# A change to a kernel

A Trainium2 kernel in raw Bass. Each change is traced through the code before it is run; then its result is given, and at the end why.

## The inputs

From the reference program:

~~~python
kernel_name = 'mk_gnn_ffn_d1_gnn_r8_a689a7'
~~~

The reference program's inputs, by name, type and shape:

~~~text
x: float32 [6250, 256]
src: int32 [100000]
dst: int32 [100000]
edge_attr_64: float32 [100000, 64]
edge_weight: float32 [100000]
L0_gnn_Wq: float32 [256, 256]
L0_gnn_bq: float32 [256]
L0_gnn_Wk: float32 [256, 256]
L0_gnn_bk: float32 [256]
L0_gnn_Wv: float32 [256, 256]
L0_gnn_bv: float32 [256]
L0_gnn_We: float32 [64, 32]
L0_gnn_be: float32 [32]
L0_gnn_Wo: float32 [256, 256]
L0_gnn_bo: float32 [256]
L0_gnn_ln1_g: float32 [256]
L0_gnn_ln1_b: float32 [256]
L0_gnn_ln2_g: float32 [256]
L0_gnn_ln2_b: float32 [256]
L0_gnn_W1: float32 [256, 1024]
L0_gnn_b1: float32 [1024]
L0_gnn_W2: float32 [1024, 256]
L0_gnn_b2: float32 [256]
L0_gnn_alpha: float32 [1]
L0_gnn_beta: float32 [1]
L0_ffn_Wg: float32 [256, 8]
L0_ffn_bg: float32 [8]
L0_ffn_W1: float32 [8, 256, 512]
L0_ffn_b1: float32 [8, 512]
L0_ffn_W2: float32 [8, 512, 256]
L0_ffn_b2: float32 [8, 256]
~~~

## The kernel

This version passes the check below. Parts that the changes do not touch are left out, as marked.

~~~python
import concourse.bass as bass
from concourse import mybir
from contextlib import ExitStack
fp32 = mybir.dt.float32
bf16 = mybir.dt.bfloat16
i32 = mybir.dt.int32
u32 = mybir.dt.uint32
ALU = mybir.AluOpType
ACT = mybir.ActivationFunctionType
AX = mybir.AxisListType
P = 128
NODES, D, HEADS, DH = 6250, 256, 8, 32
EDGES, ED = 100000, 64
FF, EXPERTS, EH = 1024, 8, 512
EPS = 1e-5
STATS_UNROLL = 10
KC = D // P
WINDOWS = 50
# ... lines 19 to 31 left out
OUT_WINDOWS = TOKEN_WINDOWS + 2
TILES = (2 * TOKEN_WINDOWS * P + EXPERTS * (2 * P - 1)) // (2 * P) * 2
PAIRS = (2 * TOKEN_WINDOWS * P + EXPERTS * (2 * P - 1)) // (2 * P)
# ... lines 35 to 38 left out
class Tools:
    def __init__(self, nc, ctx):
        self.nc, self.ctx = nc, ctx
    def sb(self, name, shape, dt=fp32):
        return self.ctx.enter_context(self.nc.sbuf_tensor(name, shape, dt))
    def ps(self, name, shape, dt=fp32):
        return self.ctx.enter_context(self.nc.psum_tensor(name, shape, dt))
    def sem(self, name):
        return self.ctx.enter_context(self.nc.semaphore(name))
def setup_phase(nc, g, a):
    with ExitStack() as ctx:
# ... lines 50 to 80 left out
        tp = [t.ps(f"tp_s{u}", [P, 512]) for u in range(2)]
        loaded, consts, chain = t.sem("su_loaded"), t.sem("su_consts"), t.sem("su_chain")
        gathered, rows_out, rows_in = t.sem("su_gathered"), t.sem("su_rows_out"), t.sem("su_rows_in")
        tiles_known, laid, turned, evac = t.sem("su_tiles"), t.sem("su_laid"), t.sem("su_turned"), t.sem("su_evac")
        keys_out, x_in, stats = t.sem("su_keys_out"), t.sem("su_x_in"), t.sem("su_stats")
        block = ctx.enter_context(nc.Block())
# ... lines 87 to 132 left out
        def _(dve):
            count = [0]
            def link(ins):
                count[0] += 1
                ins.then_inc(chain, 1)
                dve.wait_ge(chain, count[0])
# ... lines 139 to 203 left out
        def _(pe):
            pe.wait_ge(counted, 1)
            nc.tensor.matmul(count_ps[:, 0:TABLE_WINDOWS], ones_p[:], each, start=True, stop=True).then_inc(counts_in, 1)
            pe.wait_ge(laid, 1)
            for c in range(SCOLS):
                if c >= 2:
                    pe.wait_ge(evac, c - 1)
                for n, rows in enumerate((key_g, srcf_g, ew_g)):
                    nc.tensor.transpose(tp[c % 2][:, n * P:(n + 1) * P], rows[:, c, :], g.ident[:]).then_inc(turned, 1)
def variances(nc, link, st, tmp, var_ready):
    me, ve, mo, vo = st[:, :, 1], st[:, :, 2], st[:, :, 4], st[:, :, 5]
    s, d, v = tmp[:, 0, :], tmp[:, 1, :], tmp[:, 2, :]
    link(nc.vector.tensor_tensor(s, me, mo, ALU.add))
    link(nc.vector.tensor_tensor(d, me, mo, ALU.subtract))
    link(nc.vector.tensor_tensor(v, ve, vo, ALU.add))
    link(nc.vector.tensor_scalar(v, v, 1.0 / D, EPS, ALU.mult, ALU.add))
    link(nc.vector.tensor_tensor(d, d, d, ALU.mult))
    nc.vector.scalar_tensor_tensor(v, d, 0.25, v, ALU.mult, ALU.add).then_inc(var_ready, 1)
def scales(nc, link, tmp, mv, mv_ready):
    link(nc.vector.reciprocal(mv[:, 0, :], tmp[:, 2, :]))
    nc.vector.scalar_tensor_tensor(mv[:, 1, :], tmp[:, 0, :], -0.5, mv[:, 0, :],
                                   ALU.mult, ALU.mult).then_inc(mv_ready, 1)
def node_phase(nc, g, a):
    HALF = WINDOWS // 2
    with ExitStack() as ctx:
        t = Tools(nc, ctx)
        xs, st = g.xs, g.st
        tmp = t.sb("tmp", [P, 4, WINDOWS])
# ... lines 232 to 234 left out
        xn = t.sb("xn", [P, 2, D])
        xT = t.sb("xT", [P, 2, KC, P])
        kv = g.spare[:, 0:4 * D].rearrange("p (u c) -> p u c", u=2)
        tp = [t.ps(f"tp_a{u}", [P, 512]) for u in range(2)]
        qk_ps = [t.ps(f"qk_ps{u}", [P, 512]) for u in range(2)]
        v_ps = [t.ps(f"v_ps{u}", [P, 512]) for u in range(2)]
        w_in, chain = t.sem("na_w_in"), t.sem("na_chain")
        var_ready, root_ready, mv_ready = t.sem("na_var"), t.sem("na_root"), t.sem("na_mv")
        xn_ready = t.sem("na_xn")
        xn_turned, xT_ready, qkv_taken = t.sem("na_turned"), t.sem("na_xT"), t.sem("na_taken")
        qkv_ready, zeroed = t.sem("na_qkv"), t.sem("na_zeroed")
        kv_out = [t.sem("na_kv_out0"), t.sem("na_kv_out1")]
        block = ctx.enter_context(nc.Block())
# ... lines 248 to 265 left out
        def _(pool):
            nc.gpsimd.memset(g.q[:, WINDOWS:, :], 0.0).then_inc(zeroed, 1)
            pool.wait_ge(zeroed, 1)
        @block.vector
        def _(dve):
            count = [0]
            def link(ins):
                count[0] += 1
                ins.then_inc(chain, 1)
                dve.wait_ge(chain, count[0])
# ... lines 276 to 306 left out
            def trip(i, last_trip):
                for u in range(2):
                    w = i * 2 + u
                    if not (last_trip and u):
                        gain(w + 1, u + 1)
                    dve.wait_ge(qkv_ready, w + 3)
                    nc.vector.tensor_tensor(g.q[:, bass.ds(w, 1), :].rearrange("p o d -> p (o d)"), qk_ps[u][:, 0:D],
                                            bqkv[:, 0:D], ALU.add)
                    dve.wait_ge(kv_out[u], i * 16 + 16)
                    nc.vector.tensor_tensor(kv[:, u, 0:D], qk_ps[u][:, D:2 * D], bqkv[:, D:2 * D], ALU.add)
                    nc.vector.tensor_tensor(kv[:, u, D:2 * D], v_ps[u][:, 0:D], bqkv[:, 2 * D:3 * D],
                                            ALU.add).then_inc(qkv_taken, 1)
# ... lines 319 to 325 left out
        def _(act):
# ... lines 327 to 331 left out
            def norm(w, u):
                act.wait_ge(xn_turned, w + 1)
                nc.scalar.activation(xn[:, u:u + 1, :], xs[:, bass.ds(w, 1), :], ACT.Identity,
                                     bias=g.mv1[:, 1, bass.ds(w, 1)],
                                     scale=g.mv1[:, 0, bass.ds(w, 1)]).then_inc(xn_ready, 1)
            def trip(i, last_trip):
                for u in range(2):
                    w = i * 2 + u
                    if not last_trip:
                        norm(w + 2, u)
# ... lines 342 to 347 left out
        def _(pe):
            def turn(w, u):
                pe.wait_ge(xn_ready, w + 1)
                pe.wait_ge(xT_ready, w + 1)
                for c in range(KC):
                    last = nc.tensor.transpose(tp[u % 2][:, c * P:(c + 1) * P], xn[:, u % 2, c * P:(c + 1) * P], g.ident[:])
                last.then_inc(xn_turned, 1)
            def trip(i, last_trip):
# ... lines 356 to 379 left out
def gather_rows(nc, pool, table, rows, rows_in, staged, stage, carried):
    with pool.Fori(0, TRIPS) as i:
        for p in range(BODY):
            pool.wait_ge(staged, i * BODY + p + 1)
            pool.sem_inc(carried, 1)
# ... lines 385 to 391 left out
    _, values = nc.values_load_multi_w_load_instructions(
        row[0:1, bass.ds(first, count)], engines=[engine], min_val=0, max_val=most,
        skip_runtime_bounds_check_because="each row is worked out on the chip within these bounds, whatever the data is")
    return values
def score_phase(nc, g, a):
    with ExitStack() as ctx:
# ... lines 398 to 421 left out
        staged, w_in = t.sem("sc_staged"), t.sem("sc_w_in")
        block = ctx.enter_context(nc.Block())
# ... lines 424 to 427 left out
        def _(sp):
            def load_edges(n, p):
                sp.wait_ge(ef_free, n + 1)
                sp.dma_start(rel_row[:, p:p + 1, :], rel_units[:, bass.ds(n, 1), :]).then_inc(rel_in[p], 16)
                tiles = values_of(nc, g.tile_row, mybir.EngineType.SP, n * UNIT, UNIT, EDGE_TILES - 1)
                for s, tile in enumerate(tiles):
                    rows = slice(s % 2 * ED, (s % 2 + 1) * ED)
                    sp.dma_start(ef[rows, p, s // 2, :],
                                 ef_t[bass.ds(tile, 1), :, :].rearrange("o d e -> (o d) e")).then_inc(ef_in[p], 16)
            sp.wait_ge(cleared, 2)
            for s in range(2):
                sp.dma_start(we[s * ED:(s + 1) * ED, s * DH:(s + 1) * DH], a.We).then_inc(w_in, 16)
# ... lines 440 to 448 left out
        def _(pool):
# ... lines 450 to 455 left out
            with pool.Fori(0, TRIPS) as i:
                for p in range(BODY):
# ... lines 458 to 461 left out
                    pool.sem_inc(g.carried, 1)
# ... lines 463 to 467 left out
        def _(dve):
            dve.sem_inc(k_free, BODY)
            for p in range(BODY):
                dve.sem_inc(v_out[p], 16)
            dve.sem_inc(ep_used, 2)
            dve.sem_inc(q_used, 2)
# ... lines 474 to 490 left out
            def trip(i, last_trip):
                for p in range(BODY):
                    n = i * BODY + p
                    more = not (last_trip and p == BODY - 1)
                    if more:
                        add_edges(i, n + 1, p + 1)
                    sum_heads(n, p)
                    if more:
                        times_q(n + 1, p + 1)
# ... lines 500 to 511 left out
        def _(act):
            def select(n, slot):
                act.wait_ge(spread, n + 1)
                nc.scalar.activation(far[:, slot % 2, :], spread_ps[slot % 2][:], ACT.Abs,
                                     bias=minus_p[:]).then_inc(far_ready, 1)
                act.wait_ge(far_ready, n + 3)
                act.wait_ge(q_ready, n + 1)
                nc.scalar.activation(onehotT[:, slot % 2, :, :].rearrange("p s m -> p (s m)"), far[:, slot % 2, :],
                                     ACT.Relu, bias=one_p[:], scale=-1.0).then_inc(hot_ready, 1)
            def stage_rows(n, slot):
                act.wait_ge(ep_used, n - BODY + 3)
                nc.scalar.copy(stage[:, slot % BODY, :], g.src[:, bass.ds(n * UNIT, UNIT)]).then_inc(staged, 1)
# ... lines 524 to 527 left out
            def trip(i, last_trip):
                for p in range(BODY):
                    n = i * BODY + p
                    store_values(i, n, p)
                    if not last_trip:
                        stage_rows(n + BODY, p)
                    if not (last_trip and p == BODY - 1):
                        select(n + 1, p + 1)
# ... lines 536 to 548 left out
        def _(pe):
# ... lines 550 to 561 left out
            def trip(i, last_trip):
# ... lines 563 to 577 left out
            pe.sem_inc(ef_free, BODY)
            pe.sem_inc(far_ready, 2)
            pe.sem_inc(q_ready, 2)
# ... lines 581 to 589 left out
            pe.wait_ge(w_in, 32)
# ... lines 591 to 596 left out
def softmax_phase(nc, g, a):
    with ExitStack() as ctx:
# ... lines 599 to 610 left out
        gap_ready, chain = t.sem("mx_gap"), t.sem("mx_chain")
        weighted, turned, taken = t.sem("mx_weighted"), t.sem("mx_turned"), t.sem("mx_taken")
# ... lines 613 to 615 left out
        block = ctx.enter_context(nc.Block())
# ... lines 617 to 622 left out
        def _(dve):
            count = [0]
            def link(ins):
                count[0] += 1
                ins.then_inc(chain, 1)
                dve.wait_ge(chain, count[0])
# ... lines 629 to 634 left out
            for b in range(BATCHES):
                dve.wait_ge(turned, b + 1)
                nc.vector.tensor_copy(sT_flat[:, b * 512:(b + 1) * 512], tps[b % 2][:]).then_inc(taken, 1)
            dve.wait_ge(taken, BATCHES)
            def sweep(turn, gaps, data, out, last, step):
# ... lines 640 to 643 left out
                dve.wait_ge(row_ready, turn + 1)
                ps = row_ps[0:1, 0:2 * P].rearrange("o (n c h) -> o n h c", n=2, h=HEADS)
# ... lines 646 to 658 left out
                dve.wait_ge(carry_ready, turn + 1)
# ... lines 660 to 676 left out
        def _(act):
            act.wait_ge(ends_ready, 1)
            act.dma_start(gap[0:P - HEADS, CHUNK:CHUNK + 1], gap[HEADS:P, 0:1]).then_inc(gap_ready, 16)
            for b in range(BATCHES):
                if b == 0:
                    act.wait_ge(max_ready, 1)
                nc.scalar.activation(sT_flat[:, b * 512:(b + 1) * 512], sT_flat[:, b * 512:(b + 1) * 512],
                                     ACT.Exp).then_inc(exp_ready, 1)
        @block.tensor
        def _(pe):
            pe.wait_ge(weighted, CHUNKS)
            for b in range(BATCHES):
# ... lines 689 to 692 left out
                last.then_inc(turned, 1)
            for turn in range(2):
                pe.wait_ge(ends_ready, turn + 1)
# ... lines 696 to 698 left out
                pe.wait_ge(shift_ready, turn + 1)
# ... lines 700 to 707 left out
def gather_phase(nc, g, a):
    RING = 4
    LAPS = GROUPS // RING
    with ExitStack() as ctx:
# ... lines 712 to 723 left out
        block = ctx.enter_context(nc.Block())
# ... lines 725 to 728 left out
        def _(sp):
            with sp.Fori(0, LAPS) as i:
                for r in range(RING):
                    j = i * RING + r
                    base = base_of(mybir.EngineType.SP, j)
                    sp.wait_ge(summed, j + 1)
                    sp.dma_start(v[:, r, :, 0:D], v_steps[:, bass.ds(base, UNIT), :]).then_inc(v_in[r], 16)
        @block.scalar
        def _(act):
            act.wait_ge(cleared, 2)
            with act.Fori(0, LAPS) as i:
                for r in range(RING):
                    j = i * RING + r
                    act.wait_ge(placed, j + 1)
                    for s in range(UNIT):
                        nc.scalar.activation(far[:, r % 2, s, :], g.iota_row[:], ACT.Abs, bias=place[:, r, s:s + 1],
                                             scale=-1.0).then_inc(far_ready, 1)
                    act.wait_ge(summed, j + 1)
                    act.wait_ge(far_ready, (j + 1 + RING) * UNIT)
                    nc.scalar.activation(onehot[:, r, :, :], far[:, r % 2, :, :], ACT.Relu,
                                         bias=one_p[:], scale=-1.0).then_inc(selected, 1)
        @block.gpsimd
        def _(pool):
            nc.gpsimd.memset(one_p[:], 1.0).then_inc(cleared, 1)
            pool.sem_inc(far_ready, RING * UNIT)
            with pool.Fori(0, LAPS) as i:
                for r in range(RING):
                    j = i * RING + r
                    base = base_of(mybir.EngineType.Pool, j)
                    pool.wait_ge(far_ready, (j + 1) * UNIT)
                    nc.gpsimd.tensor_tensor(place[:, r, :], g.rel[:, bass.ds(base, UNIT)],
                                            bcast(g.first_key[:, bass.ds(j, 1)], [P, UNIT]), ALU.subtract).then_inc(placed, 1)
                    pool.wait_ge(summed, j + 1)
                    nc.gpsimd.tensor_copy(v[:, r, :, D:ACC], g.scores[:, bass.ds(base, UNIT), :]).then_inc(exp_in, 1)
        @block.vector
        def _(dve):
# ... lines 765 to 782 left out
            nc.vector.memset(g.acc[:], 0.0).then_inc(cleared, 1)
            dve.sem_inc(added, RING)
# ... lines 785 to 791 left out
        def _(pe):
            pe.sem_inc(summed, RING)
            with pe.Fori(0, LAPS) as i:
                for r in range(RING):
                    j = i * RING + r
                    pe.wait_ge(selected, j + 1)
                    pe.wait_ge(weighted, j + 1)
                    pe.wait_ge(added, j + 1)
                    for s in range(UNIT):
                        last = nc.tensor.matmul(sum_ps[r][:, 0:ACC], onehot[:, r, s, :], v[:, r, s, :],
                                                start=(s == 0), stop=(s == UNIT - 1))
                    last.then_inc(summed, 1)
def attention_out_phase(nc, g, a):
    PAIRS_W = WINDOWS // 2
    with ExitStack() as ctx:
# ... lines 807 to 813 left out
        st, tmp = t.sb("st_o", [P, WINDOWS, 6]), t.sb("tmp_o", [P, 3, WINDOWS])
        tp = [t.ps(f"tp_o{u}", [P, 512]) for u in range(2)]
        ps = [t.ps(f"ps_o{u}", [P, 512]) for u in range(2)]
        w_in, x_in = t.sem("ao_w_in"), [t.sem("ao_x_in0"), t.sem("ao_x_in1")]
        chain, attn_ready, turned, attnT_ready = t.sem("ao_chain"), t.sem("ao_attn"), t.sem("ao_turned"), t.sem("ao_attnT")
        bo_ready, with_bo = t.sem("ao_bo"), t.sem("ao_with_bo")
        h0_ready, proj_ready, x1_ready, stats = t.sem("ao_h0"), t.sem("ao_proj"), t.sem("ao_x1"), t.sem("ao_stats")
        ffn_in = t.sem("ao_ffn_in")
        var_ready, root_ready, mv_ready = t.sem("ao_var"), t.sem("ao_root"), t.sem("ao_mv")
        block = ctx.enter_context(nc.Block())
        x_w = a.x.rearrange("(w p) d -> p w d", p=P)
        def pairs(eng, step, tail):
            trips = (PAIRS_W - tail) // 2
            with eng.Fori(0, trips) as i:
# ... lines 828 to 832 left out
        def _(sp):
            def load(n, u, i, more):
                sp.wait_ge(h0_ready, n + 1)
                sp.dma_start(xs[:, u, :, :], x_w[:, bass.ds(n * 2, 2), :]).then_inc(x_in[u], 16)
            sp.dma_start(wo[:], a.Wo.rearrange("(c p) n -> p c n", p=P)).then_inc(w_in, 16)
            sp.dma_start(bo[:, 0, :], bcast(a.bo, [P, D])).then_inc(w_in, 16)
            sp.dma_start(alpha[:], bcast(a.alpha, [P, 1])).then_inc(w_in, 16)
            sp.sem_inc(h0_ready, 2)
            w1, w2, b1, b2, beta, gain, bias = g.ffn_weights
            sp.dma_start(w1[:], a.W1.rearrange("(c p) n -> p c n", p=P)).then_inc(ffn_in, 16)
            sp.dma_start(w2[:], a.W2.rearrange("(c p) n -> p c n", p=P)).then_inc(ffn_in, 16)
            with nc.allow_non_contiguous_dma(reason="short vectors"):
                for into, vector in ((b1, a.b1), (gain, a.ln2_g), (bias, a.ln2_b)):
# ... lines 846 to 853 stand in the diff
                pool.wait_ge(h0_ready, n + 3)
                nc.gpsimd.tensor_tensor(h0[:, u, :, :], h0[:, u, :, :], bcast(bo[:], [P, 2, D]), ALU.add).then_inc(with_bo, 1)
            pool.wait_ge(bo_ready, 1)
            pairs(pool, add_bias, 0)
        @block.vector
        def _(dve):
            count = [0]
            def link(ins):
                count[0] += 1
                ins.then_inc(chain, 1)
                dve.wait_ge(chain, count[0])
            def divide(n, u):
                heads = [P, 2, HEADS, DH]
                o = g.acc[:, bass.ds(n * 2, 2), 0:D].rearrange("p s (h d) -> p s h d", d=DH)
                nc.vector.tensor_tensor(attn[:, u, :, :].rearrange("p s (h d) -> p s h d", d=DH), o,
                                        bcast(rs[:, bass.ds(n * 2, 2), :][:, :, :, None], heads),
                                        ALU.mult).then_inc(attn_ready, 1)
            def finish(n, u, i, more):
                if more:
                    dve.wait_ge(turned, n + 1)
# ... lines 874 to 879 left out
                for s in range(2):
                    nc.vector.bn_stats(st[:, bass.ds(n * 2 + s, 1), :], g.acc[:, bass.ds(n * 2 + s, 1), 0:D]).then_inc(stats, 1)
            dve.sem_inc(x1_ready, 2)
            dve.wait_ge(w_in, 48)
# ... lines 884 to 889 left out
            dve.wait_ge(stats, WINDOWS)
            variances(nc, link, st, tmp, var_ready)
            dve.wait_ge(root_ready, 1)
            scales(nc, link, tmp, g.mv1, mv_ready)
            dve.wait_ge(mv_ready, 1)
        @block.scalar
        def _(act):
            def take_turned(n, u):
                act.wait_ge(turned, n + 1)
                nc.scalar.copy(attnT[:, u, :, :].rearrange("p s d -> p (s d)"), tp[u][:]).then_inc(attnT_ready, 1)
            def normed_x(n, u, i, more):
# ... lines 901 to 904 left out
                for s in range(2):
                    w = n * 2 + s
                    last = nc.scalar.activation(h0[:, u, s, :], xs[:, u, s, :], ACT.Identity, bias=g.mv0[:, 1, bass.ds(w, 1)],
                                                scale=g.mv0[:, 0, bass.ds(w, 1)])
# ... lines 909 to 911 left out
            act.wait_ge(var_ready, 1)
            nc.scalar.activation(tmp[:, 2, :], tmp[:, 2, :], ACT.Sqrt).then_inc(root_ready, 1)
        @block.tensor
        def _(pe):
            def turn(n, u):
                pe.wait_ge(attn_ready, n + 1)
                for s in range(2):
                    for c in range(KC):
                        cols = slice(c * P, (c + 1) * P)
                        last = nc.tensor.transpose(tp[u][:, s * D + c * P:s * D + (c + 1) * P], attn[:, u, s, cols], g.ident[:])
                last.then_inc(turned, 1)
            def project(n, u, i, more):
# ... lines 924 to 927 left out
                for s in range(2):
                    for c in range(KC):
                        last = nc.tensor.matmul(ps[u][:, s * D:(s + 1) * D], attnT[:, u, s, c * P:(c + 1) * P], wo[:, c, :],
                                                start=(c == 0), stop=(c == KC - 1))
                last.then_inc(proj_ready, 1)
            pe.wait_ge(w_in, 48)
            turn(0, 0)
            pairs(pe, project, 1)
def ffn_weights(t):
    FC = FF // P
    return (t.sb("w1_f", [P, KC, FF]), t.sb("w2_f", [P, FC, D]), t.sb("b1_f", [P, FC]), t.sb("b2_f", [P, D]),
            t.sb("beta", [P, 1]), t.sb("gain_f", [P, KC]), t.sb("bias_f", [P, KC]))
def ffn_phase(nc, g, a):
    HALF = WINDOWS // 2
    FC = FF // P
    HR = 4
    with ExitStack() as ctx:
# ... lines 945 to 947 left out
        xn = t.sb("xn_f", [P, 2, D])
        xT = t.sb("xT_f", [P, KC, 2 * P])
# ... lines 950 to 978 stand in the diff
                    last = nc.vector.tensor_scalar(xn[:, s:s + 1, :], g.acc[:, bass.ds(w, 1), 0:D],
                                                   g.mv1[:, 0, bass.ds(w, 1)], g.mv1[:, 1, bass.ds(w, 1)], ALU.mult, ALU.add)
                last.then_inc(xn_ready, 1)
            def gain(n):
                dve.wait_ge(turned, n + 1)
                for c in range(KC):
# ... lines 985 to 995 stand in the diff
                dve.wait_ge(part_ready, i * 2 + 4)
                x1 = g.acc[:, bass.ds(i * 2, 2), 0:D]
                nc.vector.scalar_tensor_tensor(x1, part[:], beta[:], x1, ALU.mult, ALU.add).then_inc(x2_ready, 1)
# ... lines 999 to 1029 stand in the diff
                pe.wait_ge(xn_ready, n + 1)
                for c in range(KC):
                    for s in range(2):
# ... lines 1033 to 1039 stand in the diff
                    for c in range(KC):
                        last = nc.tensor.matmul(h_ps[f % HR][:, 0:2 * P], w1[:, c, f * P:(f + 1) * P], xT[:, c, :],
                                                start=(c == 0), stop=(c == KC - 1))
# ... lines 1043 to 1048 stand in the diff
                        if s == 0 and f % HR == 0:
                            pe.wait_ge(h_act, i * FC + f + 2 * HR)
# ... lines 1051 to 1073 stand in the diff
        total, rank = t.sb("total", [P, EXPERTS, SLOTS_W]), t.sb("rank", [P, EXPERTS, SLOTS_W])
        ran = t.sb("ran", [P, EXPERTS, SLOTS_W])
        ones = t.sb("ones_r", [P, EXPERTS * SLOTS_W])
        before = t.sb("before", [P, P])
        iota_p = t.sb("iota_p_r", [P, 1])
        ends, starts, pairs, pair_ends = (t.sb(name, [P, EXPERTS]) for name in ("ends_r", "starts_r", "pairs_r", "pair_ends"))
        pairs_i = t.sb("pairs_i", [P, EXPERTS], i32)
# ... lines 1081 to 1083 left out
        SETS = SLOTS_W // SET
        tile_i = t.sb("tile_i_r", [P, SLOTS_W], i32)
        tile_f, lane_f = t.sb("tile_f_r", [P, SLOTS_W]), t.sb("lane_f_r", [P, SLOTS_W])
# ... lines 1087 to 1108 stand in the diff
            sp.dma_start(g.w2[:].rearrange("p e c n -> p (e c) n"),
                         a.E2.rearrange("e (c p) n -> p (e c) n", p=P)).then_inc(weights_in, 16)
            with nc.allow_non_contiguous_dma(reason="short vectors"):
                sp.dma_start(g.b1[:], a.eb1.rearrange("e (c p) -> p e c", p=P)).then_inc(weights_in, 16)
            sp.dma_start(g.b2[:].rearrange("p e d -> p (e d)"), bcast(a.eb2, [P, EXPERTS * D])).then_inc(weights_in, 16)
# ... lines 1114 to 1128 stand in the diff
        @block.gpsimd
        def _(pool):
            nc.gpsimd.iota(iota_p[:], [[0, 1]], base=0, channel_multiplier=1,
                           allow_small_or_imprecise_dtypes=True).then_inc(consts, 1)
            nc.gpsimd.memset(ones[:], 1.0).then_inc(consts, 1)
            nc.gpsimd.iota(token[:].rearrange("p (w k) -> p w k", k=2), [[P, W], [0, 2]], base=1, channel_multiplier=1,
                           allow_small_or_imprecise_dtypes=True).then_inc(consts, 1)
# ... lines 1136 to 1158 stand in the diff
            def link(ins):
# ... lines 1160 to 1183 stand in the diff
            by_expert = [P, W, EXPERTS]
            experts = bcast(g.iota_row[:, None, 0:EXPERTS], by_expert)
            link(nc.vector.tensor_tensor(scores, scores, bcast(bg[:, None, :], by_expert), ALU.add))
            for k in range(2):
                link(nc.vector.tensor_reduce(out=best[:], in_=scores, op=ALU.max, axis=AX.X))
                link(nc.vector.tensor_tensor(work[:], scores, bcast(best[:, :, None], by_expert), ALU.is_equal))
                link(nc.vector.scalar_tensor_tensor(work[:], work[:], -float(EXPERTS), experts, ALU.mult, ALU.add))
                link(nc.vector.tensor_reduce(out=chosen[:], in_=work[:], op=ALU.min, axis=AX.X))
                link(nc.vector.scalar_tensor_tensor(work[:], experts, -float(EXPERTS), bcast(chosen[:, :, None], by_expert),
# ... lines 1193 to 1235 left out
            for e in range(EXPERTS):
                link(nc.vector.scalar_tensor_tensor(of_pair[:], g.iota_row[0:1, 0:PAIRS], pair_ends[0:1, e:e + 1],
                                                    of_pair[:], ALU.is_ge, ALU.add))
            link(nc.vector.tensor_scalar(of_pair[:], of_pair[:], float(EXPERTS - 1), None, ALU.min))
            link(nc.vector.tensor_copy(g.expert_row[:], of_pair[:]))
            dve.wait_ge(tokens_sum, SETS)
            sums = token_ps[:, 0:TILES]
            link(nc.vector.scalar_tensor_tensor(spare_row[:], sums, 0.0, spare_row[:], ALU.is_equal, ALU.mult))
            link(nc.vector.scalar_tensor_tensor(spare_row[:], sums, -1.0, spare_row[:], ALU.add, ALU.add))
# ... lines 1245 to 1274 stand in the diff
                for n, weights in enumerate((ones[:, 0:P], before[:])):
                    nc.tensor.matmul(count_ps[2 * h + n][:, 0:HALF_E * SLOTS_W], weights, slots,
                                     start=True, stop=True).then_inc(counted, 1)
            for n in range(SETS):
                pe.wait_ge(hot_tile, n + 1)
                for k in range(SET):
                    pe.wait_ge(hot_lane, n * SET + k + 1)
                    last = nc.tensor.matmul(token_ps[:, 0:TILES], in_lane[:, n % 2, k, :], in_tile[:, n % 2, k, :],
                                            start=(n + k == 0), stop=(n == SETS - 1 and k == SET - 1))
                last.then_inc(tokens_sum, 1)
def expert_phase(nc, g, a):
    HC = EH // P
    RING = 4
    LAST = PAIRS - 1
    with ExitStack() as ctx:
        t = Tools(nc, ctx)
        x = t.sb("x_m", [P, RING, 2, D])
        xT = t.sb("xT_m", [P, 2, KC, 2 * P])
# ... lines 1293 to 1295 left out
        tp = [t.ps(f"tp_m{u}", [P, 512]) for u in range(2)]
        h_ps = [t.ps(f"h_ps_m{f}", [P, 512]) for f in range(HC)]
        y_ps = [t.ps(f"y_ps_m{u}", [P, 512]) for u in range(2)]
        x_in = [t.sem(f"mo_x_in{r}") for r in range(RING)]
        turned, fed, h_ready, h_act = t.sem("mo_turned"), t.sem("mo_fed"), t.sem("mo_h"), t.sem("mo_hact")
        y_ready, res_ready, added, left = t.sem("mo_y"), t.sem("mo_res"), t.sem("mo_added"), t.sem("mo_left")
        block = ctx.enter_context(nc.Block())
# ... lines 1303 to 1305 left out
        def _(pool):
            def gather(n):
                r = n % RING
                if n >= RING:
                    pool.wait_ge(turned, n - RING + 1)
                pool.sem_inc(g.carried, 1)
# ... lines 1312 to 1316 left out
            def add(n):
                if n >= 1:
                    pool.wait_ge(added, n * 32)
                    pool.sem_inc(left, 1)
                pool.wait_ge(res_ready, n + 3)
                pool.sem_inc(g.carried, 1)
# ... lines 1323 to 1327 left out
            pool.sem_inc(left, 2)
# ... lines 1329 to 1336 left out
        def _(dve):
            def feed(n, u, expert):
                dve.wait_ge(turned, n + 1)
                dve.wait_ge(h_ready, n * HC + 1)
                nc.vector.tensor_copy(xT[:, u, :, :].rearrange("p c n -> p (c n)"), tp[u][:])
                nc.vector.tensor_copy(w1[:, u:u + 1, :], g.w1[:, bass.ds(expert, 1), :]).then_inc(fed, 1)
            def take(n, u, expert):
                dve.wait_ge(y_ready, n + 3)
                dve.wait_ge(left, n + 1)
                nc.vector.tensor_tensor(res[:, u, :, :], y_ps[u][:].rearrange("p (s d) -> p s d", s=2),
                                        bcast(g.b2[:, bass.ds(expert, 1), :], [P, 2, D]), ALU.add).then_inc(res_ready, 1)
            dve.sem_inc(fed, 2)
            dve.sem_inc(res_ready, 2)
# ... lines 1350 to 1361 left out
        def _(act):
            def hidden(n, u):
                expert = expert_of(mybir.EngineType.Activation, n)
                act.wait_ge(y_ready, n + 1)
                for f in range(HC):
                    act.wait_ge(h_ready, (n + 2) * HC + f + 1)
                    nc.scalar.activation(hT[:, u, f, :], h_ps[f][:, 0:2 * P], ACT.Gelu,
                                         bias=g.b1[:, bass.ds(expert, 1), f]).then_inc(h_act, 1)
            act.sem_inc(h_act, HC)
            with act.Fori(0, PAIRS // 2) as i:
                for u in range(2):
                    hidden(i * 2 + u, u)
            for n in range(PAIRS // 2 * 2, PAIRS):
                hidden(n, n % 2)
        @block.tensor
        def _(pe):
            def turn(n, r, trip):
                pe.wait_ge(x_in[r], trip * 32 + 32)
                pe.wait_ge(fed, n + 1)
                for c in range(KC):
                    for s in range(2):
                        last = nc.tensor.transpose(tp[r % 2][:, (2 * c + s) * P:(2 * c + s + 1) * P],
                                                   x[:, r, s, c * P:(c + 1) * P], g.ident[:])
                last.then_inc(turned, 1)
            def up(n, u):
                pe.wait_ge(fed, n + 3)
                for f in range(HC):
                    pe.wait_ge(h_act, n * HC + f + 1)
# ... lines 1390 to 1393 left out
            def down(n, u):
                expert = expert_of(mybir.EngineType.PE, n)
                pe.wait_ge(h_act, n * HC + 2 * HC)
# ... lines 1397 to 1403 left out
            pe.sem_inc(y_ready, 2)
            pe.sem_inc(h_ready, 2 * HC)
# ... lines 1406 to 1420 left out
def program(nc, a):
    with ExitStack() as ctx:
# ... lines 1423 to 1425 left out
        g.ident = t.sb("ident", [P, P])
        g.iota_row = t.sb("iota_row", [P, P])
        g.ones = t.sb("ones", [1, P])
        g.mv0, g.mv1, g.mv2 = (t.sb(f"mv{n}", [P, 2, WINDOWS]) for n in range(3))
        g.r1 = t.sb("r1", [P, TABLE_WINDOWS * ACC])
        g.acc = g.r1[:, :].rearrange("p (w c) -> p w c", c=ACC)
        with ExitStack() as edge_ctx:
# ... lines 1433 to 1444 left out
            x_or_keys = t.sb("x_or_keys", [P, max(WINDOWS * D, KEYS + BODY * UNIT * 2 * D)])
            g.xs = x_or_keys[:, 0:WINDOWS * D].rearrange("p (w d) -> p w d", d=D)
            g.spare = x_or_keys[:, WINDOWS * D:]
            g.kv_rows = x_or_keys[:, KEYS:KEYS + BODY * UNIT * 2 * D].rearrange("p (n s c) -> p n s c", n=BODY, s=UNIT)
            g.gap = x_or_keys[:, 0:CHUNK + 1]
            g.st = t.sb("x_stats", [P, WINDOWS, 6])
            setup_phase(nc, g, a)
            g.q = g.r1[:, 0:TABLE_WINDOWS * D].rearrange("p (w d) -> p w d", d=D)
            node_phase(nc, g, a)
            score_phase(nc, g, a)
# ... lines 1455 to 1460 stand in the diff
            ffn_phase(nc, g, a)
        g.token_of = t.sb("token_of", [P, TILES], i32)
        g.expert_row = t.sb("expert_row", [1, PAIRS], i32)
        g.w1 = t.sb("expert_w1", [P, EXPERTS, KC * EH])
        g.w2 = t.sb("expert_w2", [P, EXPERTS, EH // P, D])
        g.b1, g.b2 = t.sb("expert_b1", [P, EXPERTS, EH // P]), t.sb("expert_b2", [P, EXPERTS, D])
# ... lines 1467 to 1470 left out
def kernel(**inputs):
# ... lines 1472 to 1507 left out
    a.xn_d = nc.dram_tensor("xn_table", (OUT_WINDOWS * P, D), fp32, kind="Internal").ap()
# ... lines 1509 to 1513 left out
~~~

## The check

Each version is built for the chip and then run in the instruction-level simulator with its race detector on. The run must end, and the outputs must be finite and agree with the reference within bounds. A version can fail by a data race, a semaphore race, a deadlock, NaN or inf, wrong values, a read of memory that it has not written, or a refusal by the build. The simulator fills memory that was never written with NaN and refuses most reads of bytes that still belong to an earlier tile.

## Change 1, to the kernel above

~~~diff
--- before.py
+++ after.py
@@ -846,8 +846,9 @@
                     sp.dma_start(into[:], vector.rearrange("o (c p) -> p (o c)", p=P)).then_inc(ffn_in, 16)
             sp.dma_start(b2[:], bcast(a.b2, [P, D])).then_inc(ffn_in, 16)
             sp.dma_start(beta[:], bcast(a.beta, [P, 1])).then_inc(ffn_in, 16)
+            sp.dma_start(g.wg[:], a.Wg.rearrange("(c p) n -> p c n", p=P)).then_inc(ffn_in, 16)
             pairs(sp, load, 0)
-            sp.wait_ge(ffn_in, 112)
+            sp.wait_ge(ffn_in, 128)
         @block.gpsimd
         def _(pool):
             def add_bias(n, u, i, more):
@@ -950,29 +951,41 @@
         hT = t.sb("hT", [P, FC, 2 * P])
         part = t.sb("part", [P, 2, D])
         st, tmp = t.sb("st_f", [P, WINDOWS, 6]), t.sb("tmp_f", [P, 3, WINDOWS])
+        xg = t.sb("xg", [P, 2, D])
+        xgT = t.sb("xgT", [P, KC, 2 * P])
         tp = t.ps("tp_f", [P, 512])
+        gate_ps = t.ps("gate_ps", [P, 2 * EXPERTS])
         h_ps = [t.ps(f"h_ps{u}", [P, 512]) for u in range(HR)]
         y_ps = [t.ps(f"y_ps{u}", [P, 512]) for u in range(2)]
         x_in = t.sem("ff_x_in")
-        chain, xn_ready, turned, xT_ready = t.sem("ff_chain"), t.sem("ff_xn"), t.sem("ff_turned"), t.sem("ff_xT")
+        xn_ready, turned, xT_ready = t.sem("ff_xn"), t.sem("ff_turned"), t.sem("ff_xT")
         h_ready, h_act, y_ready = t.sem("ff_h"), t.sem("ff_h_act"), t.sem("ff_y")
         part_ready, x2_ready, y_done, stats = t.sem("ff_part"), t.sem("ff_x2"), t.sem("ff_ydone"), t.sem("ff_stats")
         var_ready, root_ready, mv_ready = t.sem("ff_var"), t.sem("ff_root"), t.sem("ff_mv")
+        parts, recip = t.sem("ff_parts"), t.sem("ff_recip")
+        xg_ready, xg_turned, xgT_ready, xg_out = t.sem("ff_xg"), t.sem("ff_xg_turned"), t.sem("ff_xgT"), t.sem("ff_xg_out")
+        gate_ready, gs_ready = t.sem("ff_gate"), t.sem("ff_gs")
         block = ctx.enter_context(nc.Block())
         x_w = a.x.rearrange("(w p) d -> p w d", p=P)
+        xn_w = a.xn_d.rearrange("(w p) d -> p w d", p=P)
+        LAST = HALF - 1
         @block.sync
         def _(sp):
-            sp.sem_inc(y_done, 1)
-            with sp.Fori(0, HALF) as i:
+            def load(i):
                 sp.wait_ge(y_done, i + 1)
                 sp.dma_start(xs[:], x_w[:, bass.ds(i * 2, 2), :]).then_inc(x_in, 16)
+            def store(i):
+                sp.wait_ge(xg_ready, i + 1)
+                sp.dma_start(xn_w[:, bass.ds(i * 2, 2), :], xg[:]).then_inc(xg_out, 16)
+            sp.sem_inc(y_done, 1)
+            load(0)
+            with sp.Fori(1, HALF) as i:
+                load(i)
+                store(i - 1)
+            store(LAST)
+            sp.wait_ge(xg_out, HALF * 16)
         @block.vector
         def _(dve):
-            count = [0]
-            def link(ins):
-                count[0] += 1
-                ins.then_inc(chain, 1)
-                dve.wait_ge(chain, count[0])
             def norm(n):
                 for s in range(2):
                     w = n * 2 + s
@@ -985,11 +998,42 @@
                     last = nc.vector.tensor_scalar(xT[:, c, :], tp[:, c * 2 * P:(c + 1) * 2 * P],
                                                    g2[:, c:c + 1], bb2[:, c:c + 1], ALU.mult, ALU.add)
                 last.then_inc(xT_ready, 1)
-            def trip(i, last_trip):
+            def variance(i):
+                two = st[:, bass.ds(i * 2, 2), :]
+                me, ve, mo, vo = two[:, :, 1], two[:, :, 2], two[:, :, 4], two[:, :, 5]
+                s, d, v = (tmp[:, n, bass.ds(i * 2, 2)] for n in range(3))
+                dve.wait_ge(stats, i * 2 + 2)
+                nc.vector.tensor_tensor(s, me, mo, ALU.add).then_inc(parts, 1)
+                nc.vector.tensor_tensor(d, me, mo, ALU.subtract).then_inc(parts, 1)
+                nc.vector.tensor_tensor(v, ve, vo, ALU.add).then_inc(parts, 1)
+                dve.wait_ge(parts, i * 5 + 3)
+                nc.vector.tensor_scalar(v, v, 1.0 / D, EPS, ALU.mult, ALU.add).then_inc(parts, 1)
+                nc.vector.tensor_tensor(d, d, d, ALU.mult).then_inc(parts, 1)
+                dve.wait_ge(parts, i * 5 + 5)
+                nc.vector.scalar_tensor_tensor(v, d, 0.25, v, ALU.mult, ALU.add).then_inc(var_ready, 1)
+            def scale(i):
+                dve.wait_ge(root_ready, i + 1)
+                nc.vector.reciprocal(g.mv2[:, 0, bass.ds(i * 2, 2)], tmp[:, 2, bass.ds(i * 2, 2)]).then_inc(recip, 1)
+                dve.wait_ge(recip, i + 1)
+                nc.vector.scalar_tensor_tensor(g.mv2[:, 1, bass.ds(i * 2, 2)], tmp[:, 0, bass.ds(i * 2, 2)], -0.5,
+                                               g.mv2[:, 0, bass.ds(i * 2, 2)], ALU.mult, ALU.mult).then_inc(mv_ready, 1)
+            def take_xgT(i):
+                dve.wait_ge(xg_turned, i + 1)
+                dve.wait_ge(gate_ready, i + 1)
+                nc.vector.tensor_copy(xgT[:].rearrange("p c n -> p (c n)"), tp[:]).then_inc(xgT_ready, 1)
+            def take_gates(i):
+                dve.wait_ge(gate_ready, i + 2)
+                nc.vector.tensor_copy(g.gs[:, bass.ds(i * 2, 2), :],
+                                      gate_ps[:].rearrange("p (s e) -> p s e", s=2)).then_inc(gs_ready, 1)
+            def trip(i, first_trips, last_trip):
                 if not last_trip:
                     dve.wait_ge(turned, i + 1)
                     norm(i + 1)
                     gain(i + 1)
+                if first_trips != 0:
+                    scale(i - 1)
+                if first_trips is None:
+                    take_gates(i - 2)
                 for s in range(2):
                     dve.wait_ge(y_ready, i * 2 + s + 3)
                     nc.vector.tensor_tensor(part[:, s, :], y_ps[s][:, 0:D], b2[:], ALU.add).then_inc(part_ready, 1)
@@ -999,31 +1043,54 @@
                 dve.wait_ge(x2_ready, i + 1)
                 dve.wait_ge(x_in, i * 16 + 16)
                 nc.vector.tensor_tensor(x1, x1, xs[:], ALU.add).then_inc(y_done, 1)
+                if first_trips != 0:
+                    take_xgT(i - 1)
                 dve.wait_ge(y_done, i + 2)
                 for s in range(2):
                     nc.vector.bn_stats(st[:, bass.ds(i * 2 + s, 1), :], g.acc[:, bass.ds(i * 2 + s, 1), 0:D]).then_inc(stats, 1)
+                variance(i)
             dve.sem_inc(part_ready, 2)
+            dve.sem_inc(gate_ready, 1)
             norm(0)
             gain(0)
-            with dve.Fori(0, HALF - 1) as i:
-                trip(i, False)
-            trip(HALF - 1, True)
-            dve.wait_ge(stats, WINDOWS)
-            variances(nc, link, st, tmp, var_ready)
-            dve.wait_ge(root_ready, 1)
-            scales(nc, link, tmp, g.mv2, mv_ready)
-            dve.wait_ge(mv_ready, 1)
+            trip(0, 0, False)
+            trip(1, 1, False)
+            with dve.Fori(2, LAST) as i:
+                trip(i, None, False)
+            trip(LAST, None, True)
+            scale(LAST)
+            take_gates(LAST - 1)
+            take_xgT(LAST)
+            take_gates(LAST)
+            dve.wait_ge(gs_ready, HALF)
         @block.scalar
         def _(act):
-            act.sem_inc(h_act, HR)
-            with act.Fori(0, HALF) as i:
+            def hidden(i):
                 act.wait_ge(y_ready, i * 2 + 2)
                 for f in range(FC):
                     act.wait_ge(h_ready, i * FC + f + 1)
                     nc.scalar.activation(hT[:, f, :], h_ps[f % HR][:, 0:2 * P], ACT.Gelu,
                                          bias=b1[:, f:f + 1]).then_inc(h_act, 1)
-            act.wait_ge(var_ready, 1)
-            nc.scalar.activation(tmp[:, 2, :], tmp[:, 2, :], ACT.Sqrt).then_inc(root_ready, 1)
+            def final_norm(i):
+                act.wait_ge(var_ready, i + 1)
+                v = tmp[:, 2, bass.ds(i * 2, 2)]
+                nc.scalar.activation(v, v, ACT.Sqrt).then_inc(root_ready, 1)
+                act.wait_ge(mv_ready, i + 1)
+                act.wait_ge(xg_turned, i)
+                act.wait_ge(xg_out, i * 16)
+                for s in range(2):
+                    w = i * 2 + s
+                    last = nc.scalar.activation(xg[:, s:s + 1, :], g.acc[:, bass.ds(w, 1), 0:D], ACT.Identity,
+                                                bias=g.mv2[:, 1, bass.ds(w, 1)], scale=g.mv2[:, 0, bass.ds(w, 1)])
+                last.then_inc(xg_ready, 1)
+            act.sem_inc(h_act, HR)
+            hidden(0)
+            hidden(1)
+            final_norm(0)
+            with act.Fori(2, HALF) as i:
+                hidden(i)
+                final_norm(i - 1)
+            final_norm(LAST)
         @block.tensor
         def _(pe):
             def turn(n):
@@ -1033,7 +1100,23 @@
                         last = nc.tensor.transpose(tp[:, (2 * c + s) * P:(2 * c + s + 1) * P],
                                                    xn[:, s, c * P:(c + 1) * P], g.ident[:])
                 last.then_inc(turned, 1)
-            def trip(i, last_trip):
+            def turn_final(i):
+                pe.wait_ge(xg_ready, i + 1)
+                pe.wait_ge(xgT_ready, i + 1)
+                for c in range(KC):
+                    for s in range(2):
+                        last = nc.tensor.transpose(tp[:, (2 * c + s) * P:(2 * c + s + 1) * P],
+                                                   xg[:, s, c * P:(c + 1) * P], g.ident[:])
+                last.then_inc(xg_turned, 1)
+            def gates(i):
+                pe.wait_ge(xgT_ready, i + 2)
+                pe.wait_ge(gs_ready, i)
+                for s in range(2):
+                    for c in range(KC):
+                        last = nc.tensor.matmul(gate_ps[:, s * EXPERTS:(s + 1) * EXPERTS], xgT[:, c, s * P:(s + 1) * P],
+                                                g.wg[:, c, :], start=(c == 0), stop=(c == KC - 1))
+                last.then_inc(gate_ready, 1)
+            def trip(i, first_trips, last_trip):
                 pe.wait_ge(xT_ready, i + 1)
                 for f in range(FC):
                     pe.wait_ge(h_act, i * FC + f + 1)
@@ -1043,6 +1126,8 @@
                     last.then_inc(h_ready, 1)
                 if not last_trip:
                     turn(i + 1)
+                if first_trips is None:
+                    gates(i - 2)
                 pe.wait_ge(part_ready, i * 2 + 2)
                 for s in range(2):
                     for f in range(FC):
@@ -1051,23 +1136,27 @@
                         last = nc.tensor.matmul(y_ps[s][:, 0:D], hT[:, f, s * P:(s + 1) * P], w2[:, f, :],
                                                 start=(f == 0), stop=(f == FC - 1))
                     last.then_inc(y_ready, 1)
+                if first_trips != 0:
+                    turn_final(i - 1)
             pe.sem_inc(y_ready, 2)
+            pe.sem_inc(xgT_ready, 1)
             turn(0)
-            with pe.Fori(0, HALF - 1) as i:
-                trip(i, False)
-            trip(HALF - 1, True)
+            trip(0, 0, False)
+            trip(1, 1, False)
+            with pe.Fori(2, LAST) as i:
+                trip(i, None, False)
+            trip(LAST, None, True)
+            gates(LAST - 1)
+            turn_final(LAST)
+            gates(LAST)
 def route_phase(nc, g, a):
     W = TOKEN_WINDOWS
     SLOTS_W = 2 * W
     HALF_E = EXPERTS // 2
     with ExitStack() as ctx:
         t = Tools(nc, ctx)
-        wg, bg = t.sb("wg", [P, KC, EXPERTS]), t.sb("bg", [P, EXPERTS])
-        XR = 4
-        xn = t.sb("xn_r", [P, XR, 2, D])
+        gs, bg = g.gs, t.sb("bg", [P, EXPERTS])
         zeros = t.sb("zeros_r", [P, D])
-        xT = t.sb("xT_r", [P, 2, KC, 2 * P])
-        gs = t.sb("gs", [P, WINDOWS, EXPERTS])
         best, chosen = t.sb("best", [P, W]), t.sb("chosen", [P, W])
         work = t.sb("work", [P, W, EXPERTS])
         hot = t.sb("hot", [P, EXPERTS, W, 2])
@@ -1087,22 +1176,16 @@
         token = t.sb("token_r", [P, SLOTS_W])
         spare_row = t.sb("spare_row", [P, TILES])
         in_tile, in_lane = t.sb("in_tile", [P, 2, SET, TILES]), t.sb("in_lane", [P, 2, SET, P])
-        tp = [t.ps(f"tp_r{u}", [P, 512]) for u in range(2)]
-        gate_ps = [t.ps(f"gate_ps{u}", [P, 512]) for u in range(2)]
         count_ps = [t.ps(f"count_ps{n}", [P, 512]) for n in range(4)]
-        token_ps = gate_ps[0]
+        token_ps = t.ps("token_ps", [P, 512])
         w_in, weights_in, y_out = t.sem("rt_w_in"), t.sem("rt_weights_in"), t.sem("rt_y_out")
-        xn_ready, turned, xT_ready = t.sem("rt_xn"), t.sem("rt_turned"), t.sem("rt_xT")
-        gate_ready, gs_ready = t.sem("rt_gate"), t.sem("rt_gs")
         consts, chain, hot_ready, counted = t.sem("rt_consts"), t.sem("rt_chain"), t.sem("rt_hot"), t.sem("rt_counted")
         hot_tile, hot_lane, tokens_sum = t.sem("rt_hot_tile"), t.sem("rt_hot_lane"), t.sem("rt_tokens_sum")
-        xn_out = [t.sem(f"rt_xn_out{r}") for r in range(XR)]
         zeros_out = t.sem("rt_zeros_out")
         block = ctx.enter_context(nc.Block())
         xn_w = a.xn_d.rearrange("(w p) d -> p w d", p=P)
         @block.sync
         def _(sp):
-            sp.dma_start(wg[:], a.Wg.rearrange("(c p) n -> p c n", p=P)).then_inc(w_in, 16)
             sp.dma_start(bg[:], bcast(a.bg, [P, EXPERTS])).then_inc(w_in, 16)
             sp.dma_start(g.w1[:].rearrange("p e (c n) -> p (e c) n", c=KC),
                          a.E1.rearrange("e (c p) n -> p (e c) n", p=P)).then_inc(weights_in, 16)
@@ -1114,15 +1197,6 @@
             sp.dma_start(a.out.rearrange("(w p) d -> p w d", p=P), g.acc[:, 0:OUT_WINDOWS, 0:D]).then_inc(y_out, 16)
             sp.wait_ge(consts, 4)
             sp.dma_start(xn_w[:, WINDOWS, :], zeros[:]).then_inc(zeros_out, 16)
-            def store(n, r):
-                sp.wait_ge(xn_ready, n + 1)
-                sp.dma_start(xn_w[:, bass.ds(n * 2, 2), :], xn[:, r, :, :]).then_inc(xn_out[r], 16)
-            with sp.Fori(0, WINDOWS // 8) as i:
-                for r in range(XR):
-                    store(i * XR + r, r)
-            store(WINDOWS // 2 - 1, 0)
-            for r in range(XR):
-                sp.wait_ge(xn_out[r], 16 * (len(range(r, WINDOWS // 2, XR)) + 1))
             sp.wait_ge(zeros_out, 16)
             sp.wait_ge(weights_in, 64)
             sp.wait_ge(y_out, 16)
@@ -1136,23 +1210,6 @@
             nc.gpsimd.memset(zeros[:], 0.0).then_inc(consts, 1)
             nc.gpsimd.iota(spare_row[:].rearrange("p (n s) -> p n s", s=2), [[0, TILES // 2], [P, 2]], base=W * P + 1,
                            channel_multiplier=1, allow_small_or_imprecise_dtypes=True).then_inc(consts, 1)
-        @block.scalar
-        def _(act):
-            def norm_pair(n, r, trip):
-                act.wait_ge(turned, n + 1)
-                act.wait_ge(xn_out[r], trip * 16 + 16)
-                for s in range(2):
-                    w = n * 2 + s
-                    last = nc.scalar.activation(xn[:, r, s:s + 1, :], g.acc[:, bass.ds(w, 1), 0:D], ACT.Identity,
-                                                bias=g.mv2[:, 1, bass.ds(w, 1)], scale=g.mv2[:, 0, bass.ds(w, 1)])
-                last.then_inc(xn_ready, 1)
-            act.sem_inc(turned, 2)
-            for r in range(XR):
-                act.sem_inc(xn_out[r], 16)
-            with act.Fori(0, WINDOWS // 8) as i:
-                for r in range(XR):
-                    norm_pair(i * XR + r, r, i)
-            norm_pair(WINDOWS // 2 - 1, 0, WINDOWS // 8)
         @block.vector
         def _(dve):
             count = [0]
@@ -1160,24 +1217,7 @@
                 count[0] += 1
                 ins.then_inc(chain, 1)
                 dve.wait_ge(chain, count[0])
-            def take_xT(n, u):
-                dve.wait_ge(turned, n + 3)
-                dve.wait_ge(gate_ready, n + 1)
-                nc.vector.tensor_copy(xT[:, u, :, :].rearrange("p c n -> p (c n)"), tp[u][:]).then_inc(xT_ready, 1)
-            def take_gates(n, u):
-                dve.wait_ge(gate_ready, n + 3)
-                nc.vector.tensor_copy(gs[:, bass.ds(n * 2, 2), :],
-                                      gate_ps[u][:, 0:2 * EXPERTS].rearrange("p (s e) -> p s e", s=2)).then_inc(gs_ready, 1)
-            dve.sem_inc(xT_ready, 2)
-            dve.sem_inc(gs_ready, 2)
-            take_xT(0, 0)
-            with dve.Fori(0, WINDOWS // 4) as i:
-                for u in range(2):
-                    take_xT(i * 2 + u + 1, 1 - u)
-                    take_gates(i * 2 + u, u)
-            take_gates(WINDOWS // 2 - 1, 0)
-            dve.wait_ge(gs_ready, WINDOWS // 2 + 2)
-            dve.wait_ge(w_in, 32)
+            dve.wait_ge(w_in, 16)
             dve.wait_ge(consts, 5)
             link(nc.vector.tensor_scalar(before[:], g.iota_row[:], iota_p[:], None, ALU.is_gt))
             scores = gs[:, 0:W, :]
@@ -1245,30 +1285,6 @@
             link(nc.vector.tensor_copy(g.token_of[:], spare_row[:]))
         @block.tensor
         def _(pe):
-            def turn(n, r):
-                pe.wait_ge(xn_ready, n + 1)
-                pe.wait_ge(xT_ready, n + 1)
-                for c in range(KC):
-                    for s in range(2):
-                        last = nc.tensor.transpose(tp[r % 2][:, (2 * c + s) * P:(2 * c + s + 1) * P],
-                                                   xn[:, r, s, c * P:(c + 1) * P], g.ident[:])
-                last.then_inc(turned, 1)
-            def gates(n, u):
-                pe.wait_ge(xT_ready, n + 3)
-                pe.wait_ge(gs_ready, n + 1)
-                for s in range(2):
-                    for c in range(KC):
-                        last = nc.tensor.matmul(gate_ps[u][:, s * EXPERTS:(s + 1) * EXPERTS], xT[:, u, c, s * P:(s + 1) * P],
-                                                wg[:, c, :], start=(c == 0), stop=(c == KC - 1))
-                last.then_inc(gate_ready, 1)
-            pe.sem_inc(gate_ready, 2)
-            pe.wait_ge(w_in, 32)
-            turn(0, 0)
-            with pe.Fori(0, WINDOWS // 8) as i:
-                for r in range(XR):
-                    turn(i * XR + r + 1, (r + 1) % XR)
-                    gates(i * XR + r, r % 2)
-            gates(WINDOWS // 2 - 1, 0)
             pe.wait_ge(hot_ready, 1)
             for h in range(2):
                 slots = hot[:, h * HALF_E:(h + 1) * HALF_E, :, :].rearrange("p e w k -> p (e w k)")
@@ -1455,6 +1471,7 @@
             softmax_phase(nc, g, a)
             gather_phase(nc, g, a)
         t = Tools(nc, ctx)
+        g.gs, g.wg = t.sb("gs", [P, WINDOWS, EXPERTS]), t.sb("wg", [P, KC, EXPERTS])
         with ExitStack() as ffn_ctx:
             g.ffn_weights = ffn_weights(Tools(nc, ffn_ctx))
             attention_out_phase(nc, g, a)
~~~

### Trace

1. The hunks in order.
   - Attention-out SP: adds a DMA into `g.wg`; the `ffn_in` wait goes from 112 to 128.
   - FFN buffers: adds `xg`, `xgT`, PSUM `gate_ps` [128,16], `xn_w` and the semaphores `parts`, `recip`, `xg_*`, `gate_ready`, `gs_ready`; drops `chain`.
   - FFN SP: `load`, plus `store` from `xg` to `xn_d`.
   - FFN DVE: per-trip `variance`, `scale`, `take_xgT`, `take_gates`; two trips peeled.
   - FFN ACT: `hidden` and `final_norm`.
   - FFN PE: `turn_final`, `gates`.
   - Route: loses norm, turn, gates, stores and their semaphores; `token_ps` becomes its own bank; `w_in` drops from 32 to 16.
   - Program: allocates `g.gs`, `g.wg`.

2. `ffn_in`: the DMAs are w1, w2, three short vectors, b2 and beta, so 7·16 = 112. With wg that makes 128, which matches. `g.wg` is filled before the FFN block, under the same name that `gates` reads. In route the only remaining `w_in` DMA is bg, so 16 matches. The PE wait on `w_in` guarded `wg`, which route no longer reads.

3. Space. `gs` is 50·8·4 = 1600 bytes and `wg` 64 bytes per partition, now living longer; `xg` and `xgT` add 2 KiB each. Route gives back 8 KiB of `xn_r` and 4 KiB of `xT_r`. FFN PSUM is tp 1 + gate 1 + h 4 + y 2 = 8 banks when each tensor has its own, exactly the number the Trainium skill gives. Route uses 4 + 1. Both fit. `gate_ps` is the only PSUM tensor here declared narrower than 512; its placement is the builder's affair and the printed lines show no sharing.

4. Can `turn` and `turn_final` overwrite the single `tp` before DVE has read it?
   - PE trip i runs h(i), `turn(i+1)`, `gates(i-2)`, y(i), `turn_final(i-1)`.
   - `turn(3)` at i=2 must follow `take_xgT(0)`. It waits `xn_ready` 4, posted by `norm(3)` in DVE trip 2, while `take_xgT(0)` sits in DVE trip 1. The Trainium skill's tensor engine page states that DVE is strict FIFO, so the earlier read is behind that increment.
   - `turn_final(1)` at i=2 must follow `gain(3)`. It waits `xg_ready` 2, from `final_norm(1)`, which waits `mv_ready` 2, from `scale(1)`, issued after `gain(3)` on DVE.
   - At i=24 there is no `turn`. `turn_final(24)` waits `xgT_ready` 25 = 1 + takes 0..23.
   
   Both directions close.

5. `xgT` and `gate_ps` reuse.
   - `take_xgT(i)` waits `gate_ready` i+1, with 1 preset: i=0 needs 1, i=1 needs 2, so `gates(0)` has finished reading.
   - `gates(i)` waits `xgT_ready` i+2: `gates(0)` needs 2 = preset 1 + `take_xgT(0)`. Its `gs_ready` i means `take_gates(i-1)` is done.
   - End: `gates(23)` needs `xgT_ready` 25 and `gs_ready` 23, the latter supplied by takes 0..22. `gates(24)` needs 26 and 24. The last `take_gates(24)` needs `gate_ready` 26 = 1 + 25. The last wait, `gs_ready` 25, is met.
   
   The two groups in `gate_ps` run one after the other, so the second `start` clears the bits of a finished sum, not its data.

6. Can the preset increments meet a wait wrongly? `dve.sem_inc(gate_ready, 1)` stands on the only waiter. The first PE increment needs `take_xgT(0)`, which follows that wait. `pe.sem_inc(xgT_ready, 1)` also stands on its waiter, and DVE's first increment needs `turn_final(0)`. Each is ordered.

7. `xg` reuse. `final_norm(i)` waits `xg_turned` i and `xg_out` 16i before writing. Store i issues only after `xg_ready` i+1, so one store at most is in flight on `xg_out`, and a multiple of 16 means the full completion the DMA page asks for. The last SP wait is 400 = 25·16.

8. Is there a cycle among SP, DVE, ACT and PE?
   - Trip 0: y(0) needs `part_ready` 2, preset. DVE trip 0 ends with `variance(0)`.
   - Trip 1: ACT `hidden(1)` needs `y_ready` 4, from y(0). DVE runs `norm(2)`, `gain(2)`, then `scale(0)`, waiting `root_ready` 1 from ACT after `hidden(1)`; that needs only h(1) from PE. y(1) needs `part_ready` 4 from trip 0. `turn_final(0)` needs `xg_ready` 1, available after `scale(0)`. `take_xgT(0)` follows y(1) in both queues.
   - Trip 10: `take_gates(8)` needs `gate_ready` 10 from `gates(8)`, which needs `xgT_ready` 10, given in DVE trip 9. `gates(8)` precedes y(10) on PE and `take_gates(8)` precedes the y wait on DVE.
   - SP: load(10) follows store(8), which needs `xg_ready` 9, from `final_norm(8)`, dependent on DVE trip 9 `scale(8)`. DVE trip 9 needs load(9), issued before store(8).
   - Tail: `scale(24)` follows `variance(24)`; ACT's last `final_norm(24)` does Sqrt first. `gates(23)` precedes `turn_final(24)` on PE, and DVE takes gates 23 before `take_xgT(24)`.
   
   No cycle appears.

9. Same-engine reads in `variance`. `stats` waits 2i+2, matching two `bn_stats` per trip. `parts` gains five per trip: three adds, wait 5i+3, two more, wait 5i+5. At i=24 the waits are 123 and 125, exact. The Trainium skill's Vector page warns that the pipeline flush alone does not protect a dependent read; here each dependent step has its own wait. `scale` waits `recip` i+1 between the reciprocal and its use. ACT reads `mv2` after `mv_ready`, and `g.acc` after y_done, stats, var and mv in chain.

10. Values. v = (ve+vo)/256 + EPS + 0.25·(me−mo)², then Sqrt, reciprocal and −0.5·sum·reciprocal: the same arithmetic as `variances` and `scales`, by column pairs 0..49. The transpose layout (2c+s)·128 matches `xgT[:, c, s*P:...]`. `x1` is final when `bn_stats` runs, after `y_done` i+2. `xn_d` windows 0..49 are stored here and window 50 by route's zeros, disjoint.

11. Route remainder. `scores = gs[:, 0:W, :]` now reads `g.gs`, whose 50 windows were all written in FFN and waited on. `token_ps` starts with its own first `start=True` matmul. The consts count of 5 and the PE wait on `hot_ready` are untouched.

12. Every added ring closes by count from first trip to last. The riskiest access is the shared `tp` bank: `turn(i+1)` after `take_xgT(i-2)`, closed by `pe.wait_ge(xn_ready, n + 1)`, and `turn_final(i-1)` after `gain(i+1)`, closed through `mv_ready` and `xg_ready`. What remains is the narrow `gate_ps` placement and builder limits not visible here. The forecast is that the version passes.

Verdict before the run: it passes the check (chance of passing: 84 in 100).

### Result

The version passed the check.

## Why change 1 passed

A near version failed with a data race:

~~~text
PsumBankConflict: PSUM bank conflict (core 0): DVE READ(y_ps0) and the earlier PE WRITE(y_ps0) both use PSUM bank 6, partitions 0-31, and nothing orders them: the earlier instruction is PE instruction #3244 and engine DVE is only synchronized with PE instructions through #3236.
Prior Instruction I-3773 :  PE Matmult out=[dt.float32@y_ps0_set:[[512, 128], [1, 256]]] in=[dt.float32@w2_f_set+1792:[[2048, 128], [1, 256]], dt.float32@hT_set+1792:[[2048, 128], [1, 128]]] start_tensor_calc=False stop_tensor_calc=True tile_size=(128, 128) tile_position=(0, 0)  update:S[ff_y]++1
[cut]
~~~

From that version to this one:

~~~diff
--- before.py
+++ after.py
@@ -955,5 +955,5 @@
         xgT = t.sb("xgT", [P, KC, 2 * P])
         tp = t.ps("tp_f", [P, 512])
-        tpg = t.ps("tp_g", [P, 512])
+        gate_ps = t.ps("gate_ps", [P, 2 * EXPERTS])
         h_ps = [t.ps(f"h_ps{u}", [P, 512]) for u in range(HR)]
         y_ps = [t.ps(f"y_ps{u}", [P, 512]) for u in range(2)]
@@ -966,5 +966,4 @@
         xg_ready, xg_turned, xgT_ready, xg_out = t.sem("ff_xg"), t.sem("ff_xg_turned"), t.sem("ff_xgT"), t.sem("ff_xg_out")
         gate_ready, gs_ready = t.sem("ff_gate"), t.sem("ff_gs")
-        gate_ps = y_ps[0][:, D:D + 2 * EXPERTS]
         block = ctx.enter_context(nc.Block())
         x_w = a.x.rearrange("(w p) d -> p w d", p=P)
@@ -1022,9 +1021,9 @@
                 dve.wait_ge(xg_turned, i + 1)
                 dve.wait_ge(gate_ready, i + 1)
-                nc.vector.tensor_copy(xgT[:].rearrange("p c n -> p (c n)"), tpg[:]).then_inc(xgT_ready, 1)
+                nc.vector.tensor_copy(xgT[:].rearrange("p c n -> p (c n)"), tp[:]).then_inc(xgT_ready, 1)
             def take_gates(i):
                 dve.wait_ge(gate_ready, i + 2)
                 nc.vector.tensor_copy(g.gs[:, bass.ds(i * 2, 2), :],
-                                      gate_ps.rearrange("p (s e) -> p s e", s=2)).then_inc(gs_ready, 1)
+                                      gate_ps[:].rearrange("p (s e) -> p s e", s=2)).then_inc(gs_ready, 1)
             def trip(i, first_trips, last_trip):
                 if not last_trip:
@@ -1107,5 +1106,5 @@
                 for c in range(KC):
                     for s in range(2):
-                        last = nc.tensor.transpose(tpg[:, (2 * c + s) * P:(2 * c + s + 1) * P],
+                        last = nc.tensor.transpose(tp[:, (2 * c + s) * P:(2 * c + s + 1) * P],
                                                    xg[:, s, c * P:(c + 1) * P], g.ident[:])
                 last.then_inc(xg_turned, 1)
~~~

The weak place is PSUM. `gate_ps = t.ps("gate_ps", [P, 2 * EXPERTS])` gives the gate sums a tensor apart from `y_ps`.

In the near version `gate_ps = y_ps[0][:, D:D + 2 * EXPERTS]` put them in bank 6 beside the y sums. PE issues `gates(i - 2)` just before the y matmuls, and `take_gates` waits only for `gate_ready`. The blamed write is the f = 7, s = 0 matmul into `y_ps0`. It is #3244, eight past the #3236 to which DVE was synchronized, as many as the FC = 8 matmuls of one half. The message does not name the reading instruction, but DVE's only other read of `y_ps0`, the add into `part`, waits for `y_ready`, so the reader was the `take_gates` copy. Disjoint columns do not help: the message and the Trainium skill's PSUM page both count bank and partitions.

The separate tensor needed a bank. The near version already held tp, tpg, four h and two y, eight in all, so `tpg` was folded into `tp`. That sharing is safe. `turn(i+1)` waits for `xn_ready` from `norm(i+1)`, queued on DVE behind `take_xgT(i-2)`. `turn_final(i-1)` follows `gain(i+1)` through `scale(i-1)`, `mv_ready` and `xg_ready`. `turn_final` and `gates` also wait for `xgT_ready`.

On a chip. No chip run of this version is shown, and a pass in the simulator leaves that open.

The trace in hindsight. Step 4 decided it: both directions on the shared `tp` are ordered, and its counts recount correctly (`xn_ready` 4 for `turn(3)`, `xgT_ready` 25 = 1 + 24 for `turn_final(24)`). Step 5 closes reuse of `gate_ps`. Step 9's "three adds" is false: they are two adds and one subtract; its 5i+3 and 5i+5 waits are right. Step 3 left the placement of the narrow `gate_ps` to the builder, resting on unseen behaviour; the pass settles that doubt for the checker, as the build fitted and no bank conflict was raised. Step 3 never asked what sharing a bank with `y_ps` would have cost, the risk the near run shows.

To carry over. When a small matmul result moves between a bank of its own and spare columns of another accumulator, check whether PE's next writes to that bank wait for the reader; and when two transposes are merged into one bank to free space, trace both reuse directions.
